# Which sampling products the Scalar engine moves out of PSUM instead of the Vector engine, for images 1 to 3

A Trainium2 kernel in raw Bass, reviewed for correctness before it was run.

## The reference

~~~python
import numpy as np
import jax
import jax.numpy as jnp
def _softmax(x, axis=-1):
    return jax.nn.softmax(x, axis=axis)
def _gelu(x):
    return jax.nn.gelu(x, approximate=True)
def _silu(x):
    return jax.nn.silu(x)
def _sigmoid(x):
    return jax.nn.sigmoid(x)
def _layernorm(x, axis=-1, eps=1e-05):
    m = jnp.mean(x, axis=axis, keepdims=True)
    v = jnp.var(x, axis=axis, keepdims=True)
    return (x - m) / jnp.sqrt(v + eps)
def _scatter_add(tgt, idx, src, axis=0):
    return tgt.at[idx].add(src)
def _segment_sum(src, seg, n):
    return jax.ops.segment_sum(src, seg, n)
kernel_name = 'mk_conv_attn_hybrid_d2_conv_nhwc256_r2_672dbb'
def setup_inputs(seed: int=0):
    np.random.seed(seed)
    _w = jnp.asarray
    def _rec_inputs():
        import jax
        import jax.numpy as jnp
        _gk = jax.random.key(seed)
        x = -0.0002928 + 1 * jax.random.normal(jax.random.fold_in(_gk, 1), (4, 32, 32, 128), jnp.float32)
        return x
    x = _rec_inputs()
    def _L0_conv_setup():
        import jax, jax.numpy as jnp
        import numpy as np
        import math
        B, H, W, CIN = (4, 32, 32, 128)
        G, C, K = (8, 32, 9)
        MAX_SCALE = 6.0
        def _dcn_sample(v, deform, weights):
            b_, h_, w_, g_, c_ = v.shape
            ww = jnp.arange(w_, dtype=v.dtype)[None, None, :, None, None]
            hh = jnp.arange(h_, dtype=v.dtype)[None, :, None, None, None]
            px = ww + deform[..., 0]
            py = hh + deform[..., 1]
            x0 = jnp.floor(px)
            y0 = jnp.floor(py)
            wx1 = px - x0
            wx0 = 1.0 - wx1
            wy1 = py - y0
            wy0 = 1.0 - wy1
            bidx = jnp.arange(b_)[:, None, None, None, None]
            gidx = jnp.arange(g_)[None, None, None, :, None]
            def gather(yi, xi):
                valid = ((yi >= 0) & (yi < h_) & (xi >= 0) & (xi < w_)).astype(v.dtype)
                yc = jnp.clip(yi, 0, h_ - 1).astype(jnp.int32)
                xc = jnp.clip(xi, 0, w_ - 1).astype(jnp.int32)
                return v[bidx, yc, xc, gidx] * valid[..., None]
            samp = gather(y0, x0) * (wy0 * wx0)[..., None] + gather(y0, x0 + 1) * (wy0 * wx1)[..., None] + gather(y0 + 1, x0) * (wy1 * wx0)[..., None] + gather(y0 + 1, x0 + 1) * (wy1 * wx1)[..., None]
            return jnp.einsum('bhwgkc,bhwgk->bhwgc', samp, weights)
        key = jax.random.key(seed)
        ks = jax.random.split(key, 10)
        s = 0.02
        x = jax.random.normal(ks[0], (B, H, W, CIN), dtype=jnp.float32)
        v_w = jax.random.normal(ks[1], (CIN, G * C), dtype=jnp.float32) * s
        v_b = jax.random.normal(ks[2], (G * C,), dtype=jnp.float32) * s
        qd_w = jax.random.normal(ks[3], (CIN, G * K * 2), dtype=jnp.float32) * s
        qd_b = jax.random.normal(ks[4], (G * K * 2,), dtype=jnp.float32) * s
        qs_w = jax.random.normal(ks[5], (CIN, G * K), dtype=jnp.float32) * s
        qw_w = jax.random.normal(ks[6], (CIN, G * K), dtype=jnp.float32) * s
        qw_b = jax.random.normal(ks[7], (G * K,), dtype=jnp.float32) * s
        out_w = jax.random.normal(ks[8], (G * C, CIN), dtype=jnp.float32) * s
        out_b = jax.random.normal(ks[9], (CIN,), dtype=jnp.float32) * s
        n = int(math.isqrt(K))
        d = np.linspace(-1.0, 1.0, n, dtype=np.float32)
        gx, gy = np.meshgrid(d, d, indexing='xy')
        prior = jnp.asarray(np.stack([gx, gy], axis=-1).reshape(1, 1, 1, 1, K, 2))
        sc = np.array([(i + 1) / G - 0.0001 for i in range(G)], dtype=np.float32)
        dscale = jnp.asarray(np.log(sc / (1.0 - sc)).reshape(1, 1, 1, G, 1, 1))
        return dict(x=x, v_w=v_w, v_b=v_b, qd_w=qd_w, qd_b=qd_b, qs_w=qs_w, qw_w=qw_w, qw_b=qw_b, out_w=out_w, out_b=out_b, prior=prior, dscale=dscale)
    _L0_conv_all = _L0_conv_setup()
    _L0_conv_in = {k: v for k, v in _L0_conv_all.items() if k in ('v_w', 'v_b', 'qd_w', 'qd_b', 'qs_w', 'qw_w', 'qw_b', 'out_w', 'out_b', 'prior', 'dscale')}
    del _L0_conv_all
    def _L1_attn_setup():
        import jax, jax.numpy as jnp
        import numpy as np
        HEADS, DIM_HEAD = (8, 32)
        BASE_TEMP, EPSILON = (0.5, 1e-06)
        key = jax.random.key(seed)
        ks = jax.random.split(key, 6)
        s = lambda k, sh, fan: jax.random.normal(k, sh, jnp.float32) * fan ** (-0.5)
        return {'x': jax.random.normal(ks[0], (2, 50000, 128), jnp.float32), 'W_x': s(ks[1], (256, 128), 128), 'b_x': jnp.zeros((256,), jnp.float32), 'W_slice': s(ks[2], (32, 32), 32), 'b_slice': jnp.zeros((32,), jnp.float32), 'W_temp': s(ks[3], (1, 32), 32), 'b_temp': jnp.zeros((1,), jnp.float32), 'W_out': s(ks[4], (128, 256), 256), 'b_out': jnp.zeros((128,), jnp.float32)}
    _L1_attn_all = _L1_attn_setup()
    _L1_attn_in = {k: v for k, v in _L1_attn_all.items() if k in ('W_x', 'b_x', 'W_slice', 'b_slice', 'W_temp', 'b_temp', 'W_out', 'b_out')}
    del _L1_attn_all
    def _L1_ffn_setup():
        import jax, jax.numpy as jnp
        import numpy as np
        TOP_K = 2
        LN_EPS = 1e-05
        key = jax.random.key(seed)
        ks = jax.random.split(key, 8)
        B, S, D, E, H = (16, 512, 128, 8, 512)
        x = jax.random.normal(ks[0], (B, S, D), dtype=jnp.float32)
        Wr = jax.random.normal(ks[1], (D, E), dtype=jnp.float32) * 0.1
        br = jnp.zeros((E,), dtype=jnp.float32)
        ln_g = jnp.ones((E, D), dtype=jnp.float32)
        ln_b = jnp.zeros((E, D), dtype=jnp.float32)
        W1 = jax.random.normal(ks[2], (E, D, H), dtype=jnp.float32) * (1.0 / np.sqrt(D))
        b1 = jnp.zeros((E, H), dtype=jnp.float32)
        W2 = jax.random.normal(ks[3], (E, H, D), dtype=jnp.float32) * (1.0 / np.sqrt(H))
        b2 = jnp.zeros((E, D), dtype=jnp.float32)
        return {'x': x, 'Wr': Wr, 'br': br, 'ln_g': ln_g, 'ln_b': ln_b, 'W1': W1, 'b1': b1, 'W2': W2, 'b2': b2}
    _L1_ffn_all = _L1_ffn_setup()
    _L1_ffn_in = {k: v for k, v in _L1_ffn_all.items() if k in ('Wr', 'br', 'ln_g', 'ln_b', 'W1', 'b1', 'W2', 'b2')}
    del _L1_ffn_all
    return {'x': x, 'L0_conv_v_w': _L0_conv_in['v_w'], 'L0_conv_v_b': _L0_conv_in['v_b'], 'L0_conv_qd_w': _L0_conv_in['qd_w'], 'L0_conv_qd_b': _L0_conv_in['qd_b'], 'L0_conv_qs_w': _L0_conv_in['qs_w'], 'L0_conv_qw_w': _L0_conv_in['qw_w'], 'L0_conv_qw_b': _L0_conv_in['qw_b'], 'L0_conv_out_w': _L0_conv_in['out_w'], 'L0_conv_out_b': _L0_conv_in['out_b'], 'L0_conv_prior': _L0_conv_in['prior'], 'L0_conv_dscale': _L0_conv_in['dscale'], 'L1_attn_W_x': _L1_attn_in['W_x'], 'L1_attn_b_x': _L1_attn_in['b_x'], 'L1_attn_W_slice': _L1_attn_in['W_slice'], 'L1_attn_b_slice': _L1_attn_in['b_slice'], 'L1_attn_W_temp': _L1_attn_in['W_temp'], 'L1_attn_b_temp': _L1_attn_in['b_temp'], 'L1_attn_W_out': _L1_attn_in['W_out'], 'L1_attn_b_out': _L1_attn_in['b_out'], 'L1_ffn_Wr': _L1_ffn_in['Wr'], 'L1_ffn_br': _L1_ffn_in['br'], 'L1_ffn_ln_g': _L1_ffn_in['ln_g'], 'L1_ffn_ln_b': _L1_ffn_in['ln_b'], 'L1_ffn_W1': _L1_ffn_in['W1'], 'L1_ffn_b1': _L1_ffn_in['b1'], 'L1_ffn_W2': _L1_ffn_in['W2'], 'L1_ffn_b2': _L1_ffn_in['b2']}
def reference(x, L0_conv_v_w, L0_conv_v_b, L0_conv_qd_w, L0_conv_qd_b, L0_conv_qs_w, L0_conv_qw_w, L0_conv_qw_b, L0_conv_out_w, L0_conv_out_b, L0_conv_prior, L0_conv_dscale, L1_attn_W_x, L1_attn_b_x, L1_attn_W_slice, L1_attn_b_slice, L1_attn_W_temp, L1_attn_b_temp, L1_attn_W_out, L1_attn_b_out, L1_ffn_Wr, L1_ffn_br, L1_ffn_ln_g, L1_ffn_ln_b, L1_ffn_W1, L1_ffn_b1, L1_ffn_W2, L1_ffn_b2):
    import jax
    import jax.numpy as jnp
    def _L0_conv_ref(x, v_w, v_b, qd_w, qd_b, qs_w, qw_w, qw_b, out_w, out_b, prior, dscale):
        import jax, jax.numpy as jnp
        import numpy as np
        import math
        B, H, W, CIN = (4, 32, 32, 128)
        G, C, K = (8, 32, 9)
        MAX_SCALE = 6.0
        def _dcn_sample(v, deform, weights):
            b_, h_, w_, g_, c_ = v.shape
            ww = jnp.arange(w_, dtype=v.dtype)[None, None, :, None, None]
            hh = jnp.arange(h_, dtype=v.dtype)[None, :, None, None, None]
            px = ww + deform[..., 0]
            py = hh + deform[..., 1]
            x0 = jnp.floor(px)
            y0 = jnp.floor(py)
            wx1 = px - x0
            wx0 = 1.0 - wx1
            wy1 = py - y0
            wy0 = 1.0 - wy1
            bidx = jnp.arange(b_)[:, None, None, None, None]
            gidx = jnp.arange(g_)[None, None, None, :, None]
            def gather(yi, xi):
                valid = ((yi >= 0) & (yi < h_) & (xi >= 0) & (xi < w_)).astype(v.dtype)
                yc = jnp.clip(yi, 0, h_ - 1).astype(jnp.int32)
                xc = jnp.clip(xi, 0, w_ - 1).astype(jnp.int32)
                return v[bidx, yc, xc, gidx] * valid[..., None]
            samp = gather(y0, x0) * (wy0 * wx0)[..., None] + gather(y0, x0 + 1) * (wy0 * wx1)[..., None] + gather(y0 + 1, x0) * (wy1 * wx0)[..., None] + gather(y0 + 1, x0 + 1) * (wy1 * wx1)[..., None]
            return jnp.einsum('bhwgkc,bhwgk->bhwgc', samp, weights)
        b_, h_, w_, _ = x.shape
        v = (x @ v_w + v_b).reshape(b_, h_, w_, G, C)
        deform = (x @ qd_w + qd_b).reshape(b_, h_, w_, G, K, 2)
        scale = (x @ qs_w).reshape(b_, h_, w_, G, K, 1) + dscale
        deform = (deform + prior) * jax.nn.sigmoid(scale) * MAX_SCALE
        weights = (x @ qw_w + qw_b).reshape(b_, h_, w_, G, K)
        out = _dcn_sample(v, deform, weights)
        out = out.reshape(b_, h_, w_, G * C)
        return out @ out_w + out_b
    def _L1_attn_ref(x, W_x, b_x, W_slice, b_slice, W_temp, b_temp, W_out, b_out):
        import jax, jax.numpy as jnp
        import numpy as np
        HEADS, DIM_HEAD = (8, 32)
        BASE_TEMP, EPSILON = (0.5, 1e-06)
        B, N, C = x.shape
        H, D = (HEADS, DIM_HEAD)
        x_proj = (x @ W_x.T + b_x).reshape(B, N, H, D).transpose(0, 2, 1, 3)
        adaptive_temp = BASE_TEMP + jnp.clip(x_proj @ W_temp.T + b_temp, -0.4, 0.4)
        log_neg_log_eps = jnp.log(-jnp.log(jnp.float32(EPSILON)))
        slice_logits = x_proj @ W_slice.T + b_slice - log_neg_log_eps
        slice_weights = jax.nn.softmax(slice_logits / adaptive_temp, axis=2)
        slice_norm = slice_weights.sum(axis=2)
        eidetic = jnp.einsum('bhnc,bhng->bhgc', x_proj, slice_weights)
        eidetic = eidetic / (slice_norm + 1e-05)[..., None]
        processed = eidetic
        out_x = jnp.einsum('bhgc,bhng->bhnc', processed, slice_weights)
        out_x = out_x.transpose(0, 2, 1, 3).reshape(B, N, H * D)
        return out_x @ W_out.T + b_out
    def _L1_ffn_ref(x, Wr, br, ln_g, ln_b, W1, b1, W2, b2):
        import jax, jax.numpy as jnp
        import numpy as np
        TOP_K = 2
        LN_EPS = 1e-05
        B, S, D = x.shape
        N = B * S
        xt = x.reshape(N, D)
        logits = xt @ Wr + br
        probs = jax.nn.softmax(logits, axis=-1)
        top_p, top_idx = jax.lax.top_k(probs, TOP_K)
        weights = top_p / top_p.sum(axis=-1, keepdims=True)
        mu = xt.mean(axis=-1, keepdims=True)
        var = ((xt - mu) ** 2).mean(axis=-1, keepdims=True)
        xn = (xt - mu) * jax.lax.rsqrt(var + LN_EPS)
        xe = xn[None, :, :] * ln_g[:, None, :] + ln_b[:, None, :]
        h = jax.nn.gelu(jnp.einsum('end,edh->enh', xe, W1) + b1[:, None, :], approximate=False)
        y = jnp.einsum('enh,ehd->end', h, W2) + b2[:, None, :]
        y_tok = jnp.transpose(y, (1, 0, 2))
        sel = jnp.take_along_axis(y_tok, top_idx[:, :, None], axis=1)
        out = (weights[:, :, None] * sel).sum(axis=1)
        return out.reshape(B, S, D)
    def _gn(v, G=32, eps=1e-05):
        B_, H_, W_, C_ = v.shape
        g = v.reshape(B_, H_, W_, G, C_ // G)
        m = jnp.mean(g, axis=(1, 2, 4), keepdims=True)
        s = jnp.var(g, axis=(1, 2, 4), keepdims=True)
        return ((g - m) / jnp.sqrt(s + eps)).reshape(v.shape)
    def _ln_c(v, eps=1e-06):
        m = jnp.mean(v, axis=-1, keepdims=True)
        s = jnp.var(v, axis=-1, keepdims=True)
        return (v - m) / jnp.sqrt(s + eps)
    def _ln_t(v, eps=1e-05):
        m = jnp.mean(v, axis=-1, keepdims=True)
        s = jnp.var(v, axis=-1, keepdims=True)
        return (v - m) / jnp.sqrt(s + eps)
    def _to_tokens(v):
        B_, H_, W_, C_ = v.shape
        return v.reshape(B_, H_ * W_, C_)
    def _from_tokens(t, like):
        return t.reshape(like.shape)
    x = x + _L0_conv_ref(_gn(x), L0_conv_v_w, L0_conv_v_b, L0_conv_qd_w, L0_conv_qd_b, L0_conv_qs_w, L0_conv_qw_w, L0_conv_qw_b, L0_conv_out_w, L0_conv_out_b, L0_conv_prior, L0_conv_dscale)
    t = _to_tokens(x)
    t = t + _L1_attn_ref(_ln_t(t), L1_attn_W_x, L1_attn_b_x, L1_attn_W_slice, L1_attn_b_slice, L1_attn_W_temp, L1_attn_b_temp, L1_attn_W_out, L1_attn_b_out)
    t = t + _L1_ffn_ref(_ln_t(t), L1_ffn_Wr, L1_ffn_br, L1_ffn_ln_g, L1_ffn_ln_b, L1_ffn_W1, L1_ffn_b1, L1_ffn_W2, L1_ffn_b2)
    x = _from_tokens(t, x)
    return x
_drawn_inputs = setup_inputs
def setup_inputs(seed=0):
    import zlib
    import numpy as np
    out = dict(_drawn_inputs(seed))
    spreads = {'L1_attn_b_x': (0.0, 0.1),
     'L1_attn_b_slice': (0.0, 0.268),
     'L1_attn_b_out': (0.0, 0.1),
     'L1_ffn_br': (0.0, 0.1),
     'L1_ffn_ln_g': (1.0, 0.2),
     'L1_ffn_ln_b': (0.0, 0.1),
     'L1_ffn_b1': (0.0, 0.1),
     'L1_ffn_b2': (0.0, 0.1)}
    factors = {'L0_conv_v_b': 3.277, 'L0_conv_qw_b': 3.586, 'L0_conv_qd_b': 2.731}
    for name, (base, spread) in spreads.items():
        noise = np.random.default_rng([zlib.crc32(name.encode()), seed]).standard_normal(out[name].shape)
        drawn = base * np.exp(spread * noise) if base else spread * noise
        out[name] = jnp.asarray(drawn.astype(out[name].dtype))
    for name, factor in factors.items():
        out[name] = (out[name] * factor).astype(out[name].dtype)
    return out
~~~

## The kernel before

This version passed the check below.

Parts that the change does not touch are left out, as marked.

~~~python
from contextlib import ExitStack
from collections import namedtuple
import concourse.bass as bass
from concourse import mybir
F32 = mybir.dt.float32
I32 = mybir.dt.int32
U32 = mybir.dt.uint32
ALU = mybir.AluOpType
ACT = mybir.ActivationFunctionType
AX = mybir.AxisListType.X
P = 128
B, HH, WW, C = 4, 32, 32, 128
N = HH * WW
NT = N // P
TILES = B * NT
G, GC, K = 8, 32, 9
NI, NU, NV = 2, 2, 3
NA = NU * NV
AK = NA * K
HALF_ROWS = 64
GRID = 32
NJ = 2
SETS = 86
SET_TILES = NI * NA
CHUNK_SETS = (18, 18, 18, 16, 16)
CHUNK = max(CHUNK_SETS)
CHUNK_FIRST = (0, 18, 36, 54, 70)
PARTS = 2
PAIRS = ((5, 4), (5, 4), (5, 4), (4, 4), (4, 4))
DEPTH = 4
AM = SETS // NJ * NV
KINDS = 2 + NU
IMAGES_GROUPS = B * G
COLS = 4 * G * K
QN = SET_TILES * G * K
COLUMN_STEPS = NT + (SET_TILES - NT) // 2
TURN_STEPS = G // 2
MAX_SCALE = 6.0
GN_GROUP = 4
HG, S, DH = 4, 32, 32
LOG_NEG_LOG_EPS = 2.625792
EPS = 1e-5
E, HID = 8, 512
HJ = HID // P
EJ = E * HJ
TOP = 2
ROWS = TOP * NT + E - 1
TURNS = (ROWS + 3) // 4
CHUNKS = (0, 8, 16, ROWS)
RING = 4
TAIL_RING = RING + 8
GROUP_SLOTS = PARTS * len(CHUNK_SETS)
SLOTS = G * GROUP_SLOTS
LAST = IMAGES_GROUPS * GROUP_SLOTS
ALL_CHUNKS = LAST // PARTS
PREP_SLOTS = 22
COLUMN_SLOTS = tuple(range(13, 13 + COLUMN_STEPS))
COLUMN, TURN, SCALE = 4, 30, 40
TURN_PREP = tuple((31 + h, TURN + h) for h in range(TURN_STEPS))
PE_PREP = ((0, 0), (5, 2), (8, 3)) + tuple((COLUMN_SLOTS[c], COLUMN + c) for c in range(COLUMN_STEPS)) + TURN_PREP
ACT_PREP = (((0, 0), (8, 3)) + tuple((COLUMN_SLOTS[c], COLUMN + c) for c in range(1, NT))
            + ((23, SCALE), (27, 27)) + TURN_PREP)
DVE_PREP = (((1, 1), (5, 2), (9, 3), (10, 20), (11, 15))
            + tuple((COLUMN_SLOTS[c], COLUMN + c) for c in range(COLUMN_STEPS))
            + ((24, SCALE), (25, 21), (26, 22), (27, 16), (28, 19), (29, 23)))
SP_PREP = ((23, 11), (35, 12))
TURN_SLOT = 10
PE_STEPS = {9: ("turn_tn",), 10: ("xpT0",), 11: ("xpT1",), 12: ("temps",), 13: ("xp0",), 15: ("xp1",),
            18: ("logits0",), 19: ("logits1",), 20: ("logits2",), 21: ("logits3",), 23: ("turn_e0",),
            25: ("turn_e1",), 26: ("sums",), 27: ("M",), 28: ("out",), 35: ("turn_xt",), 36: ("router",),
            43: ("ranks",), 44: ("turn_gate",), 45: ("b2",)}
ACT_STEPS = {5: ("std",), 9: ("tnT",), 10: ("xpT0",), 11: ("xpT1",), 18: ("logits0",), 19: ("logits1",),
             20: ("logits2",), 21: ("logits3", "exp0"), 23: ("e0", "exp1"), 25: ("e1",), 27: ("M",),
             31: ("std1",), 35: ("xt",), 36: ("std2",), 38: ("exp",), 44: ("gateT",)}
DVE_STEPS = {3: ("stats",), 6: ("normalise",), 8: ("bout",), 12: ("temps",), 13: ("recip0",), 14: ("xp0",),
             15: ("recip1",), 16: ("xp1",), 18: ("logits0",), 19: ("logits1", "max0"), 20: ("logits2",),
             21: ("logits3", "max1"), 25: ("norms",), 26: ("bdE",), 28: ("add",), 29: ("stats1",),
             32: ("normalise1",), 34: ("stats2",), 36: ("top",), 38: ("normalise2",), 40: ("gates",), 43: ("rows",),
             44: ("columns0",), 45: ("b2",), 46: ("columns1",), 47: ("columns2",)}
WEIGHT_SLOT = 45
SORT_SLOT, SORT_SLOTS = 44, 12
ROW_SLOT = 56
TURN_ROWS_SLOTS = (61, 61, 62, 62, 63, 63)
TILE_SLOTS = tuple(range(64, 88))
PICK_SLOT, PICK_SLOTS = 89, 12
ADD_SLOT, ADD_SLOTS = 101, 5
LAST_SLOT = ADD_SLOT + ADD_SLOTS
assert len(TILE_SLOTS) == ROWS + 1 and len(TURN_ROWS_SLOTS) == TURNS
EVENTS = """
constants_made small_constants conv_weights_loaded weights_loaded x_first_loaded x_rest_loaded
conv_consts weights_turned ffn_turned turned_copied ln_cols_copied setup_done own_wait
x_transposed x_copied out_bias_added gn_chain channel_stats group_mean spread group_var group_std normalised
differenced columns_summed columns_biased values_copied sigmoid_done position_chain edges_taken edge_chain
weights_ready
rows_turned rows_copied values_stored rows_stored
rows_even rows_odd values_even values_odd
x_away x_within x_ready y_away y_within y_ready a_summed a_taken a_lifted out_summed out_copied
projected conv_added
ln_chain ln_stats ln_std ln_recip tile_normalised tn_turned tnT_copied xpT_summed xpT_copied
temps_summed scale_chain rtemp_ready xp_summed xp_copied bout_added logits_summed logits_biased logits_done
max_chain max_done exp_done norm_chain scale_done e_turned e_copied slice_sums bdE_done M_summed M_copied
attn_out attn_added en_chain en_stats1 en_std1 en_stats2 en_std2 en_ready
xn_ready xt_turned xt_copied router_summed router_chain exp_ready gate_chain gate_done gate_turned
gateT_copied b2_summed b2_added
sort_consts rows_zeroed own_chain ranks_summed rank_chain slots_ready tiles_ready columns_ready rows_sorted
tiles_loaded_0 tiles_loaded_1 tiles_loaded_2 tiles_turned tiles_scaled
ring_0 ring_1 ring_2 ring_3 ring_4 ring_5 ring_6 ring_7 ring_8 ring_9 ring_10 ring_11
hidden_summed hidden_ready expert_summed expert_copied expert_stored rows_picked rows_added image_stored
"""
def lifted(n):
    slot = n % SLOTS
    return slot % 2 == 1 and (n < SLOTS or 8 < slot < 56)
LIFTED = [0]
for _n in range(LAST):
    LIFTED.append(LIFTED[-1] + lifted(_n))
def prep_steps(table, slot):
    return [(b, step) for b in range(1, B) for when, step in table if PREP_SLOTS * (b - 1) + when == slot]
def turn_of(slot):
    return [q for q in range(TURNS) if TURN_ROWS_SLOTS[q] == slot]
def tile_of(slot):
    return [i for i in range(ROWS + 1) if TILE_SLOTS[i] == slot]
def works(b, slot):
    return [(image, at) for image, at in ((b - 2, slot + SLOTS), (b - 1, slot)) if image >= 0]
def last_of(table, slot):
    return [step for when, step in table if when < slot][-1:]
def share_of(slot, first, slots, count):
    at = slot - first
    return range(count * at // slots, count * (at + 1) // slots) if 0 <= at < slots else range(0)
def conv_attn_moe(nc, t_in, out):
    x_d = t_in["x"].rearrange("b h w c -> (b h w) c").rearrange("(b t p) c -> b p t c", t=NT, p=P)
    out_d = out.rearrange("b h w c -> (b h w) c").rearrange("(b t p) c -> b p t c", t=NT, p=P)
    with ExitStack() as ctx:
        def sb(name, shape, dt=F32):
            return ctx.enter_context(nc.sbuf_tensor(name, shape, dt))
        def sem(name):
            return ctx.enter_context(nc.semaphore(name))
        s = namedtuple("Events", EVENTS.split())(*[sem(n) for n in EVENTS.split()])
        rows_loaded = (s.rows_even, s.rows_odd)
        values_loaded = (s.values_even, s.values_odd)
        rows_dram = nc.dram_tensor("set_rows", [B, P, G * KINDS * SETS], F32, kind="Internal").ap()
        sorted_dram = nc.dram_tensor("sorted_rows", [ROWS * P, C], F32, kind="Internal").ap()
        expert_dram = nc.dram_tensor("expert_rows", [ROWS * P, C], F32, kind="Internal").ap()
        values_dram = nc.dram_tensor("group_values", [B, G, N, GC], F32, kind="Internal").ap()
        ident = sb("ident", [P, P])
        gn_avg = sb("gn_avg", [P, P])
        head_mask = sb("head_mask", [P, P])
        head_pick = sb("head_pick", [P, P])
        wq = sb("wq", [C, COLS])
        wv = sb("wv", [C, G * GC])
        qbias = sb("qbias", [P, COLS])
        vbias = sb("vbias", [P, G * GC])
        prior_b = sb("prior_b", [P, K, 2])
        dscale_b = sb("dscale_b", [P, G])
        outw = sb("outw", [P, G, C])
        outb_b = sb("outb_b", [P, C])
        boutb_b = sb("boutb_b", [P, C])
        bx_b = sb("bx_b", [P, 256])
        bx_col = sb("bx_col", [P, 2])
        bslice_raw = sb("bslice_raw", [P, 1])
        bslice_col = sb("bslice_col", [P, 1])
        btemp_col = sb("btemp_col", [P, 1])
        wxT = sb("wxT", [C, 256])
        woutT = sb("woutT", [P, 2, C])
        ws_bd = sb("ws_bd", [P, P])
        wt_col = sb("wt_col", [P, 1])
        wt_bd = sb("wt_bd", [P, P])
        wr = sb("wr", [C, E])
        br_b = sb("br_b", [P, E])
        lngT = sb("lngT", [C, E])
        lnbT = sb("lnbT", [C, E])
        b1_turned = sb("b1_turned", [P, EJ])
        ring = sb("ring", [P, RING, 2, HID])
        b2 = sb("b2", [E, C])
        picked = sb("picked", [P, TOP * NT, C])
        eps_col = sb("eps_col", [P, 1])
        width_col = sb("width_col", [P, 1])
        pos = sb("pos", [P, 2, SET_TILES * K])
        row_i = sb("row_i", [P, 2], I32)
        row_f = sb("row_f", [P, 1])
        pick = sb("pick", [P, NV])
        past = sb("past", [P, NA - 1])
        lane = sb("lane", [P, NA - 2])
        count = sb("count", [P, GRID])
        zeros = sb("zeros", [P, P])
        ones = sb("ones", [P, P])
        earlier = sb("earlier", [P, P])
        before_e = sb("before_e", [P, E, E])
        full_tiles = sb("full_tiles", [P, E])
        x_tok = sb("x_tok", [P, TILES, C])
        rw = sb("rw", [P, 2, KINDS, SETS])
        vd = sb("vd", [P, 2, GRID, GC])
        ysb = sb("ysb", [P, DEPTH, CHUNK, NU, GRID])
        xsb = sb("xsb", [P, DEPTH, CHUNK, NV, GRID])
        asb = sb("asb", [P, GRID, NI, AM])
        osp = sb("osp", [P, 2, NI, NU, NJ * AM])
        REGION = 11776
        region = sb("region", [P, REGION])
        at = [0]
        def part(n):
            at[0] += n
            assert at[0] <= REGION, at[0]
            return region[:, at[0] - n:at[0]]
        xwide = part(N + 8)
        xnorm = xwide[:, 0:N]
        xdiff = part(N)
        v_flat = part(NT * G * GC)
        v_sb = v_flat.rearrange("p (t m) -> p t m", t=NT)
        q_flat = part(4 * QN)[0:SETS, :]
        q_all = q_flat.rearrange("p (q g i a k) -> p q g i a k", q=4, g=G, i=NI, a=NA)
        turn_flat = part(G * KINDS * P)
        turn_in = turn_flat.rearrange("p (g r i n) -> p g r i n", g=G, r=KINDS, i=NI)
        ring_flat = ring[:, :, :, :].rearrange("p r w n -> p (r w n)")
        rowstage = ring_flat[:, 0:G * KINDS * SETS].rearrange("p (g r n) -> p g r n", g=G, r=KINDS)
        row_diff = ring_flat[:, G * KINDS * SETS:G * KINDS * SETS + N]
        stage = picked[:, :, :].rearrange("p m c -> p (m c)")[:, 0:8 * P]
        wx_raw = stage[:, 0:2 * P].rearrange("p (h c) -> p h c", h=2)
        wout_raw = stage[:, 2 * P:4 * P]
        ws_raw = stage[:, 4 * P:5 * P]
        lng = stage[0:E, 5 * P:6 * P]
        lnb = stage[0:E, 6 * P:7 * P]
        b1_raw = stage[0:EJ, 7 * P:8 * P]
        early = asb[:, :, :, :].rearrange("p x i n -> p (x i n)")
        wd_raw = early[:, 0:2 * G * K]
        bd_raw = early[:, 2 * G * K:4 * G * K]
        pos_n = SET_TILES * K
        pos_i = early[:, 4 * G * K:4 * G * K + 2 * pos_n].bitcast(I32).rearrange("p (d n) -> p d n", d=2)
        grid_i = early[:, 4 * G * K + 2 * pos_n:4 * G * K + 2 * pos_n + GRID].bitcast(I32)
        at[0] = 0
        tn_tok = part(NT * C).rearrange("p (t c) -> p t c", t=NT)
        tnT = part(N)
        xpT = part(2 * N).rearrange("p (h n) -> p h n", h=2)
        temp_sb = part(512)
        rtemp = part(512)
        xp_tok = part(NT * 256).rearrange("p (t c) -> p t c", t=NT)
        eT = part(2 * N).rearrange("p (h n) -> p h n", h=2)
        e_tok = part(NT * 256).rearrange("p (t c) -> p t c", t=NT)
        bdE = part(2 * P).rearrange("p (h n) -> p h n", h=2)
        Msb = part(2 * P).rearrange("p (h n) -> p h n", h=2)
        at[0] = 0
        gateT = part(N)[0:E, :]
        xn_tok = part(NT * C).rearrange("p (t c) -> p t c", t=NT)
        xtT = part(N)
        row_base = part(NT * E).rearrange("p (t e) -> p t e", e=E)
        row_marks = part(TOP * NT * E).rearrange("p (c t e) -> p c t e", c=TOP, e=E)
        tile_marks = part(E * E).rearrange("p (i e) -> p i e", e=E)
        owner = part(ROWS * E).rearrange("p (i e) -> p i e", e=E)
        owner_col = part(ROWS * HJ * E).rearrange("p (i j e) -> p i j e", j=HJ, e=E)
        assert at[0] <= REGION - ROWS * C - ROWS * P - 2 * HID
        at[0] = REGION - ROWS * C - ROWS * P - 2 * HID
        xsT = part(ROWS * P).rearrange("p (i n) -> p i n", i=ROWS)
        hT = part(2 * HID).rearrange("p (r j n) -> p r j n", r=2, j=HJ)
        rows_in = region[:, REGION - ROWS * C:REGION].rearrange("p (i c) -> p i c", i=ROWS)
        rows_out = rows_in
        assert at[0] <= REGION - ROWS * C
        tail_ring = asb[:, :, :, :].rearrange("p x i n -> p (x i n)")[:, 0:(TAIL_RING - RING) * 2 * HID]\
            .rearrange("p (r w n) -> p r w n", r=TAIL_RING - RING, w=2)
        gn_stats = sb("gn_stats", [P, 2, 6])
        gn_mv = sb("gn_mv", [P, 2])
        gn_diff = sb("gn_diff", [P, 1])
        gn_mean = sb("gn_mean", [P, 1])
        gn_spread = sb("gn_spread", [P, 1])
        gn_std = sb("gn_std", [P, 1])
        gn_r = sb("gn_r", [P, 1])
        f_stats = sb("f_stats", [P, NT, 6])
        f_mv = sb("f_mv", [P, NT, 2])
        f_sd = sb("f_sd", [P, NT])
        f_r = sb("f_r", [P, NT])
        norms = sb("norms", [P, NT, 4])
        a_max = sb("a_max", [P, 2])
        a_nmax = sb("a_nmax", [P, 2])
        a_sum = sb("a_sum", [P, 2])
        a_rs = sb("a_rs", [P, 2])
        a_norm = sb("a_norm", [P, 2])
        a_rn = sb("a_rn", [P, 2])
        a_sc = sb("a_sc", [P, 2])
        gate = sb("gate", [P, NT, E])
        gate2 = sb("gate2", [P, NT, E])
        chosen = sb("chosen", [P, TOP, NT, E])
        marks = sb("marks", [P, NT + 1, E])
        tile_count = sb("tile_count", [P, E])
        first_tile = sb("first_tile", [P, E])
        row_f32 = sb("row_f32", [P, TOP * NT])
        row_no = sb("row_no", [P, TOP * NT], U32)
        reached = sb("reached", [P, ROWS, E + 1])
        owner_f = sb("owner_f", [P, ROWS])
        owner_no = sb("owner_no", [P, ROWS], I32)
        scale_col = sb("scale_col", [P, ROWS])
        shift_col = sb("shift_col", [P, ROWS])
        b1_col = sb("b1_col", [P, ROWS, HJ])
        g_w = sb("g_w", [P, TOP, NT])
        rl = sb("rl", [P, NT, E])
        top_v = sb("top_v", [P, NT, 8])
        top_i = sb("top_i", [P, NT, 8], U32)
        top_f = sb("top_f", [P, NT, 2])
        g_d = sb("g_d", [P, NT])
        g_e = sb("g_e", [P, NT])
        g_den = sb("g_den", [P, NT])
        ps = ctx.enter_context(nc.psum_tensor("ps", [P, 8, 512], F32))
        def grid_of(bank):
            return ps[:, bank, 512 - GRID:512]
        def units_of(bank):
            return ps[:, bank + 1, 512 - GRID:512]
        PRODUCT_BANK = (4, 0, 2, 4, 0, 2, 4, 0, 2, 0)
        POSITIONS_MADE, EARLY_CLEAR, TURN_CLEAR, EDGE_CLEAR, ALL_MADE = 9, 10, 13, 14, 22
        def pcol(bank, t):
            return ps[:, bank + t // 4, (t % 4) * P:(t % 4 + 1) * P]
        def two(bank):
            return ps[:, bank:bank + 2, :].rearrange("p a n -> p (a n)")
        def image(b):
            return x_tok[:, b * NT:(b + 1) * NT, :]
        def bank_of(b, use):
            return 6 if b < B - 1 else (6, 4, 2, 0)[use % 4]
# ... lines 313 to 354 left out
        def _(sp):
# ... lines 356 to 410 left out
            def load_rows_of(ig):
                b, g = ig // G, ig % G
                if ig == 2 or g == 0:
                    sp.wait_ge(s.rows_stored, 16 * (b + 1))
                if ig >= 4:
# ... lines 416 to 461 left out
            def work(b, slot):
# ... lines 463 to 468 left out
                for i in tile_of(slot):
                    if i and i - 1 + ahead < ROWS:
                        load_weights(b, i - 1 + ahead)
                    for q in range(3):
# ... lines 473 to 505 left out
        def _(pl):
# ... lines 507 to 602 left out
            for n in range(LAST):
                ch, part_no = n // PARTS, n % PARTS
                if part_no == 0:
                    if ch + 3 < ALL_CHUNKS:
                        y_distances(ch + 3)
                    if ch + 2 < ALL_CHUNKS:
                        weigh(ch + 2)
                side(n // SLOTS, n % SLOTS)
            for slot in range(LAST_SLOT + 1):
                side(B, slot)
        @block.tensor
        def _(pe):
            later_steps = [later for slot in range(SLOTS) for later in prep_steps(PE_PREP, slot)]
            def prepare(b, step):
                if b:
# ... lines 618 to 635 left out
                elif step < TURN:
                    c = step - COLUMN
                    if c == 0:
# ... lines 639 to 641 left out
                        if b == 1:
                            pe.wait_ge(s.turned_copied, 2)
                            pe.wait_ge(s.ln_cols_copied, 4)
                    elif c >= 2 and b == 0:
                        pe.wait_ge(s.columns_biased, c - 1)
                        if c >= 3:
# ... lines 648 to 781 left out
            def attend(b, step):
# ... lines 783 to 793 left out
                elif step in ("xpT0", "xpT1"):
                    h = int(step[-1])
                    pe.wait_ge(s.tnT_copied, b + 1)
                    if h and woven:
                        pe.wait_ge(s.xpT_copied, 2 * b + 1)
                    for c in range(2):
# ... lines 800 to 965 left out
            for n in range(LAST):
                ig, at = n // GROUP_SLOTS, n % GROUP_SLOTS
                b, g, slot, ch = ig // G, ig % G, n % SLOTS, n // PARTS
                if at == 1 and ig >= 2:
                    pe.wait_ge(s.conv_added, ig - 1)
                elif at == 3 and g == 0 and ig:
                    pe.wait_ge(s.conv_added, ig)
                side(b, slot)
                if at == 2 and g == 0 and ig:
                    wait_for_banks(b, slot + 1)
                    project(ig - 1)
# ... lines 977 to 983 left out
                else:
                    wait_taken(pe, n - 2)
                if ig and at == 1:
                    pe.wait_ge(s.out_copied, 4 * (ig - 1) + 2)
                elif ig and at == 2:
                    pe.wait_ge(s.out_copied, 4 * ig)
                products(n)
                if at == 0 and ig:
                    if ig >= 2 and (ig - 1) % G:
                        wait_for_banks(b, slot + 1)
                        project(ig - 2)
                    contract(ig - 1)
            wait_for_banks(B - 1, SLOTS)
            project(IMAGES_GROUPS - 2)
            contract(IMAGES_GROUPS - 1)
# ... lines 999 to 1003 left out
        def _(act):
            act.wait_ge(s.small_constants, 1)
            def prepare(b, step):
# ... lines 1007 to 1012 left out
                elif step < COLUMN + NT:
                    c = step - COLUMN
                    if c == 1 and b:
                        act.wait_ge(s.values_stored, 16 * G * b)
                    act.wait_ge(s.columns_summed, COLUMN_STEPS * b + c + 1)
# ... lines 1018 to 1028 left out
                else:
                    h, bank = step - TURN, turn_bank(b, step - TURN)
                    act.wait_ge(s.rows_turned, TURN_STEPS * b + h + 1)
                    if b:
                        act.wait_ge(s.rows_stored, 16 * b)
                    if b == 1 and h == 0:
                        act.wait_ge(s.x_away, 2 * len(CHUNK_SETS))
                        act.wait_ge(s.y_ready, 2 * NU * len(CHUNK_SETS))
# ... lines 1037 to 1074 left out
            def attend(b, step):
# ... lines 1076 to 1086 left out
                elif step[:-1] == "logits":
                    i = int(step[-1])
                    h, c = i // 2, i % 2
                    act.wait_ge(s.logits_summed, 4 * b + i + 1)
                    if b and i == 0:
                        act.wait_ge(s.expert_stored, 16 * 3 * b)
                    act.activation(eT[:, h, c * 512:(c + 1) * 512], ps[:, bank_of(b, 6 + i), :], ACT.Identity,
# ... lines 1094 to 1152 left out
            for _, step in ACT_PREP:
                if step < TURN + 2 or step == SCALE:
                    prepare(0, step)
            act.wait_ge(s.small_constants, 7)
# ... lines 1157 to 1161 left out
            for n in range(LAST):
                ch, part_no = n // PARTS, n % PARTS
                side(n // SLOTS, n % SLOTS)
                if ch + 2 < ALL_CHUNKS:
                    if part_no == 0:
# ... lines 1167 to 1171 left out
                if lifted(n):
                    lift(n)
                if n % GROUP_SLOTS == 0 and n:
                    spread_out(n // GROUP_SLOTS - 1)
            spread_out(IMAGES_GROUPS - 1)
# ... lines 1177 to 1179 left out
        def _(dve):
# ... lines 1181 to 1353 left out
            def take(n):
                bank = PRODUCT_BANK[n % GROUP_SLOTS]
                first, m = first_column(n)
                dve.wait_ge(s.a_summed, n + 1)
                if n % GROUP_SLOTS == 0 and n:
                    dve.wait_ge(s.out_summed, n // GROUP_SLOTS)
                dve.tensor_copy(asb[:, :, :, first:first + m].rearrange("p x i m -> p i x m"),
# ... lines 1361 to 1487 left out
            def find_top(b):
                RC = 2 * NT + 2
# ... lines 1490 to 1520 left out
            def find_rows(b):
                RC = 9
# ... lines 1523 to 1546 left out
            def find_columns(b, step):
                CC = 5
# ... lines 1549 to 1618 left out
            for n in range(LAST):
                ig, at, ch = n // GROUP_SLOTS, n % GROUP_SLOTS, n // PARTS
                side(ig // G, n % SLOTS)
                if at == 0 and ig >= 2 and (ig - 1) % G:
                    conv_add(ig - 2)
                elif at == 2 and ig and ig % G == 0:
                    conv_add(ig - 1)
                if n % PARTS == 0 and ch + 2 < ALL_CHUNKS:
                    dve.wait_ge(s.a_summed, n + 1)
                    bank = PRODUCT_BANK[at]
# ... lines 1629 to 1637 left out
def kernel(**inputs):
# ... lines 1639 to 1644 left out
    for name, value in inputs.items():
        a = _np.ascontiguousarray(value)
        arrays[f"in_{name}"] = a
        aps[name] = nc.dram_tensor(f"in_{name}", a.shape, _mybir.dt.from_np(a.dtype), kind="ExternalInput").ap()
    shape = arrays["in_x"].shape
    out = nc.dram_tensor("out_0", shape, _mybir.dt.float32, kind="ExternalOutput").ap()
# ... lines 1651 to 1654 left out
~~~

## The change

The sampling products of each group are copied from PSUM into `asb` partly by the Vector engine (`take`) and partly by the Scalar engine (`lift`). The change replaces the rule "odd slots between 8 and 56" for images 1 to 3 with a chosen list, `LIFTED_SLOTS`. The list moves most lifts to even slots and away from slots where the Scalar engine already has attention or router steps. Image 0 keeps its odd-slot rule, and the prefix sums in `LIFTED` follow the new predicate.

~~~diff
--- before.py
+++ after.py
@@ -76,8 +76,9 @@
              15: ("recip1",), 16: ("xp1",), 18: ("logits0",), 19: ("logits1", "max0"), 20: ("logits2",),
              21: ("logits3", "max1"), 25: ("norms",), 26: ("bdE",), 28: ("add",), 29: ("stats1",),
              32: ("normalise1",), 34: ("stats2",), 36: ("top",), 38: ("normalise2",), 40: ("gates",), 43: ("rows",),
              44: ("columns0",), 45: ("b2",), 46: ("columns1",), 47: ("columns2",)}
+LIFTED_SLOTS = (8, 12, 14, 16, 17, 22, 24, 26, 28, 30, 32, 34, 37, 38, 40, 42, 44, 46, 48, 50, 52, 54)
 WEIGHT_SLOT = 45
 SORT_SLOT, SORT_SLOTS = 44, 12
 ROW_SLOT = 56
 TURN_ROWS_SLOTS = (61, 61, 62, 62, 63, 63)
@@ -107,10 +108,9 @@
 ring_0 ring_1 ring_2 ring_3 ring_4 ring_5 ring_6 ring_7 ring_8 ring_9 ring_10 ring_11
 hidden_summed hidden_ready expert_summed expert_copied expert_stored rows_picked rows_added image_stored
 """
 def lifted(n):
-    slot = n % SLOTS
-    return slot % 2 == 1 and (n < SLOTS or 8 < slot < 56)
+    return n % 2 == 1 if n < SLOTS else n % SLOTS in LIFTED_SLOTS
 LIFTED = [0]
 for _n in range(LAST):
     LIFTED.append(LIFTED[-1] + lifted(_n))
 def prep_steps(table, slot):
~~~

## The check

The check is the build for the chip, then a run in the instruction-level simulator with its race detector on. The run must end, and the outputs must be finite and agree with the reference within bounds. The ways it can end:

A. it passes
B. a data race: two accesses to the same memory (SBUF, PSUM or DRAM) that nothing orders, a PSUM bank conflict among them
C. a semaphore race: a wait that different increments can meet, or an increment or clear that is not ordered with a wait and can change what the wait sees
D. deadlock or hang: instructions wait on each other for ever, whether the build finds the cycle, the simulator stops, or the run times out
E. NaN or inf turns up in an output or on the way
F. wrong values: finite, but they differ from the reference by more than the check allows
G. a read of memory that was never written or still holds another tile's data, or an access out of bounds
H. the build refuses the kernel: no space, an operand or instruction that the hardware rules do not allow, or a check of the builder such as low-precision accumulation
I. the chip stops the program with an error

## The review, before the run

**Counts.** `GROUP_SLOTS` is 10, `SLOTS` is 80 and `LAST` is 320. Image 0 still lifts 40 products. Images 1 to 3 lift 22 each instead of 24, so `a_lifted` ends at 106 and `a_taken` at 214. `LIFTED` is built from the same `lifted(n)` that selects `lift`, so waits written through it follow the change. The list has no duplicates and lies in 8 to 54. Semaphore totals look safe.

**What is new in kind.** Before, every lifted `n` was odd. Now 20 of the 22 listed slots are even. By `at = n % 10` they are:
- at 0: 30, 40, 50
- at 2: 12, 22, 32, 42, 52
- at 4: 14, 24, 34, 44, 54
- at 6: 16, 26, 46
- at 7: 17, 37
- at 8: 8, 28, 38, 48

Code that was only ever correct for odd lifts has to be searched for.

**PSUM bank shared by two engines on even slots.** The Vector loop runs `if n % PARTS == 0 and ch + 2 < ALL_CHUNKS:`, then `dve.wait_ge(s.a_summed, n + 1)` and `bank = PRODUCT_BANK[at]`. The tail of each product bank is kept as a grid (`grid_of(bank)`, `units_of(bank)`). So this step evidently reads the bank just filled, which was safe because an even product was always the Vector engine's to take.

At n = 88 (slot 8, bank 2) the Scalar engine now lifts that bank after the same `a_summed` count, while the Vector engine reads its tail. The Trainium skill's PSUM page says two engines on one bank and quadrant collide even when both read and the columns differ.

The order could be rescued if the Scalar branch `if part_no == 0:` waits on `x_away` for chunk `ch + 2` before `lift(n)`. That branch is hidden. If it handles y on part 0 and x on part 1, nothing orders the two.

The Tensor engine's return to the bank has the same weakness. Bank 2 from at 2 is refilled at at 5. If the hidden branch waits only on product n-3, `a_lifted` says nothing about the Vector engine's grid read. A wait on n-2 would cover it when n-2 is a Vector take.

**`asb` reused across groups at at 0.** The Tensor engine issues `products(n)` and then `contract(ig - 1)`, which reads the previous group's `asb`. `take` guards exactly this: `if n % GROUP_SLOTS == 0 and n: dve.wait_ge(s.out_summed, n // GROUP_SLOTS)`.

At n = 110, 120 and 130 (slots 30, 40, 50 of image 1), and again in images 2 and 3, that product now goes to `lift`. In the Scalar loop `lift(n)` comes before `spread_out(n // GROUP_SLOTS - 1)`, the step that would naturally wait for `out_summed`. Under the old rule `lift` never saw at 0 and needed no guard of its own. If it has none, the Scalar engine overwrites the first columns of `asb` while `contract` reads them. `a_summed >= n + 1` does not cover this, because the contraction is issued after those products.

**Vector takes after a skipped at 0.** The take at slots 31, 41 and 51 follows no guarded take in its group. It waits for `a_summed >= n + 1`. The products of at 1 are issued after `contract`, and matmuls complete in order, so this one is closed.

**Deadlock.** A lift at n needs products n. Later products need earlier takes or lifts, and the Scalar side steps at slot n precede its lift. Even with an `out_summed` wait inside `lift`, `contract` is issued without needing that lift. No cycle found.

**Values, shapes, space.** The same product columns reach the same `asb` columns whichever engine copies. Both engines compute in fp32, no allocation changes, and image 0 with its `early` overlay on `asb` is untouched. No listed lift reaches slot 56 or later, and the tail ring overlay is unaffected.

The least trusted place is the ownership of product banks and `asb` at even slots, above all at 0, where the guard stands in `take` and only the hidden body of `lift` could repeat it.

A 0.31, B 0.59, C 0.02, D 0.03, E 0.01, F 0.02, G 0.01, H 0.005, I 0.005.

Forecast: B

## The result

The version failed with a data race.

~~~text
PsumBankConflict: PSUM bank conflict (core 0): Activation READ(ps) and the earlier DVE READ(ps) both use PSUM bank 2, partitions 0-31, and nothing orders them: the earlier instruction is DVE instruction #353 and engine Activation is only synchronized with DVE instructions through #348. Two engines may not access one 2048-byte PSUM bank within the same 32-partition quadrant at the same time, reads included and whether or not their bytes overlap (here partitions 0-127 on DVE and 0-127 on Activation): the bank is one single-ported RAM per partition and the hardware does not arbitrate. On trn2 the NEFF runs to completion and NRT reports TRAINIUM_NC_ERROR_TYPE_PSUM_COLLISION (NRT_EXEC_COMPLETED_WITH_ERR, code 1004), a colliding read can return corrupted data and a colliding Activation or DVE write is mostly dropped; measured for every pairing of a PE write, an Activation read or write and a DVE read or write in one block, clean across quadrants and across banks. Order the two with a semaphore wait, or put them on different banks. (neuron-cc's scheduler fences such pairs, in a pass concourse does not run; Tile serializes the accesses to each PSUM bank.)
Prior Instruction I-20091 : DVE TensorTensor wait:S[a_summed]>=88 out=[dt.float32@xsb_set+5248:[[6912, 128], [96, 18], [1, 32]]] in=[dt.float32@rw_set+380:[[688, 128], [1, 18], [0, 32]], dt.float32@ps_set+1504:[[4096, 128], [0, 18], [1, 32]]] op=AluOpType.subtract  update:S[x_away]++1
Current Instruction I-17402 : ACT Activation wait:S[a_summed]>=89 out=[dt.float32@asb_set+105:[[8256, 128], [129, 2], [258, 32], [1, 12]]] in=[dt.float32@ps_set+1024:[[4096, 128], [512, 2], [1, 32], [32, 12]], 0, 1, 0] func=ActivationFunctionType.Copy  update:S[a_lifted]++1
~~~

## Why

**The fault.** The line `return n % 2 == 1 if n < SLOTS else n % SLOTS in LIFTED_SLOTS` hands even products to the Scalar engine. On even trips the Vector engine itself reads the bank of that same product, under `if n % PARTS == 0 and ch + 2 < ALL_CHUNKS:` followed by `bank = PRODUCT_BANK[at]`. Nothing orders that read against the lift.

**The Scalar side.** The message shows an Activation waiting for `a_summed` >= 89, reading `ps_set+1024` (bank 2 and the next) and writing `asb_set+105` with 12 columns. Column 105 is 70 / 2 * 3, the first column of the fifth chunk, and 12 is 4 pairs times `NV`. That is at 8, so n = 88: slot 8 of image 1, the first even slot in the list and the first product in the program that the new rule lifts from an even slot.

**The Vector side.** The subtract reads `ps_set+1504`, which is 2 * 512 + 480, exactly `grid_of(2)`. It writes `xsb_set+5248` = 3 * 1728 + 64, that is depth 3, the third of `NV`. It reads from set 36 in the odd half of `rw` (380 = 344 + 36). With depth taken as chunk modulo `DEPTH`, the chunk near this count that fits is 47, the third chunk of group 9.

Within the printed branch only trip 88 fits:
- Bank 2 on an even trip means at 2 or at 8.
- Trip 82 could not wait for 88 sums without blocking its own later takes.
- Trip 92 waits for 93 sums, and product 92 refills bank 2 after the lift of 88.

So in trip 88 the Vector engine reads the grid in the tail of bank 2 for chunk `ch + 3`, while the Scalar engine may copy the product out of the same bank. In the message each carries a wait on the Tensor engine's count `a_summed`, and neither waits on the other. The tool finds the Scalar engine synchronised through DVE instruction #348, and the read is #353.

**Why the old rule was clean.** The Vector engine read the grid in the bank of an even product and then took that product itself, in its own order. The odd neighbours lie in other banks: the even positions use 4, 2, 0, 4, 2 and the odd ones 0, 4, 2, 0, 0.

**Repair.** None is shown. Restoring the odd-only predicate restores the version that passed. To keep the list, one candidate is a Scalar wait before an even lift in images 1 to 3, such as `act.wait_ge(s.x_away, ch + 4)`. For n = 88 that asks for 48, the count after chunk 47's read if `x_away` rises once per chunk. It would cure this pair, because the bank would be drained only after the grid read. The Tensor engine's wait on that lift would then cover the read as well. The hidden lines of the branch may also read `units_of(bank)`, which lies in the second bank that the lift reads, and such a read would need its own check. Not run.

The changed totals (22 lifts per image instead of 24) and the rebuilt `LIFTED` sums have nothing to do with the fault.

**Not settled.** The printed wait for an even trip is `n + 1`, that is 89, but the subtract carries 88. That matches the release of `xsb` depth 3 after products 86 and 87, yet the line that sets it is not shown. The run stopped here, so the lifts at at 0, and whether `lift` repeats the `out_summed` guard of `take`, remain open.

## On a chip

Yes, whenever the two reads overlap in time. The Trainium skill's PSUM page says a ScalarE read and a VectorE read of one bank and quadrant raise `PSUM_COLLISION`, end the run with status 1004 and mostly return wrong data, even when the columns are disjoint. That the two really overlap in this kernel on a chip was not run.

## The review in hindsight

The forecast was right, and the bank conflict it described is the one reported, although its closing line ranked the lifts at at 0 above it. The step that decided it was to list the new lifts by `n % 10`, see that 20 of 22 are even, and look for code that was only correct for odd lifts. That led to the Vector loop's `bank = PRODUCT_BANK[at]` and to "At n = 88 (slot 8, bank 2)", the very pair the tool reports.

One sentence is weaker than it reads: "The order could be rescued if the Scalar branch `if part_no == 0:` waits on `x_away` for chunk `ch + 2` before `lift(n)`." The chunk was carried over from the guard `ch + 2 < ALL_CHUNKS`. The message's offsets point to chunk 47, which is `ch + 3` at n = 88, so a wait for chunk 46 would not have covered the read.

The second suspicion, `asb` overwritten at at 0, was neither confirmed nor refuted, since the run stopped before any such lift.

## What to carry to other kernels

When work that drains a PSUM bank moves from one engine to another, list every other access the old engine made to that bank; its program order may have been all that protected them, and each that shares a quadrant with the new engine's access must now be ordered against the new engine, for example by a semaphore, or moved off that bank and quadrant. Constants parked in the tail of a product bank count as accesses, because two engines may not touch one bank and quadrant together even to read disjoint columns. When a parity rule is replaced by a list, search for code keyed on that parity and work out the first newly admitted index with real bank numbers. Two waits on the same producer count do not order the two waiters.
